# A change to a kernel

A Trainium2 kernel in Tile for eight cores. Each change is traced through the code before it is run; then its result is given, and at the end why.

## The inputs

From the reference program:

~~~python
kernel_name = 'mk_macaron_d2_jaxref_r8_aea6db'
~~~

The reference program's inputs, by name, type and shape, before any split over the cores:

~~~text
L0_attn_x: bfloat16 [8, 512, 128]
L0_attn_Wq: bfloat16 [128, 128]
L0_attn_bq: bfloat16 [128]
L0_attn_Wk: bfloat16 [128, 128]
L0_attn_bk: bfloat16 [128]
L0_attn_Wv: bfloat16 [128, 128]
L0_attn_bv: bfloat16 [128]
L0_attn_Wl: bfloat16 [128, 128]
L0_attn_bl: bfloat16 [128]
L0_attn_Wo: bfloat16 [128, 128]
L0_attn_bo: bfloat16 [128]
L0_ffn_w_router: bfloat16 [128, 8]
L0_ffn_w1: bfloat16 [8, 128, 512]
L0_ffn_b1: bfloat16 [8, 512]
L0_ffn_w2: bfloat16 [8, 512, 128]
L0_ffn_b2: bfloat16 [8, 128]
L1_attn_W_in: bfloat16 [128, 512]
L1_attn_W_conv: bfloat16 [256, 1, 3]
L1_attn_W_xproj: bfloat16 [256, 96]
L1_attn_W_dt: bfloat16 [64, 256]
L1_attn_b_dt: bfloat16 [256]
L1_attn_W_out: bfloat16 [256, 128]
L1_attn_ln_g: bfloat16 [256]
L1_attn_ln_b: bfloat16 [256]
L1_ffn_router_w: bfloat16 [128, 16]
L1_ffn_gate_w: bfloat16 [16, 128, 64]
L1_ffn_up_w: bfloat16 [16, 128, 64]
L1_ffn_down_w: bfloat16 [16, 64, 128]
L1_ffn_shared_gate_w: bfloat16 [128, 128]
L1_ffn_shared_up_w: bfloat16 [128, 128]
L1_ffn_shared_down_w: bfloat16 [128, 128]
~~~

## The kernel

This version passes the check below.

~~~python
import concourse.bass as bass
from concourse import mybir
from concourse.masks import make_identity
AF = mybir.ActivationFunctionType
ALU = mybir.AluOpType
AX = mybir.AxisListType
f32 = mybir.dt.float32
bf = mybir.dt.bfloat16
i32 = mybir.dt.int32
f32r = mybir.dt.float32r
T = 512
E = 128
def input_shard_spec():
    return {"L0_attn_x": (("core_a", "core_b", "hbm"), None, None)}
class K:
    def __init__(self, tc, ins, outs):
        self.tc, self.nc, self.ins, self.outs = tc, tc.nc, ins, outs
    def load(self):
        nc, ins, w = self.nc, self.ins, self.wp
        self.x_in = []
        for h in range(2):
            t = w.tile([128, 2, E], bf, name=f"x_in{h}")
            nc.sync.dma_start(out=t[:], in_=ins["L0_attn_x"][0, h * 256:(h + 1) * 256].rearrange("(p u) e -> p u e", u=2))
            self.x_in.append(t)
        self.b1r = w.tile([1, 8, 512], bf, name="b1r")
        nc.scalar.dma_start(out=self.b1r[:], in_=ins["L0_ffn_b1"].rearrange("(o i) h -> o i h", o=1))
        self.wr0 = w.tile([128, 8], bf, name="wr0")
        nc.scalar.dma_start(out=self.wr0[:], in_=ins["L0_ffn_w_router"][:, :])
        self.b2 = w.tile([8, 128], bf, name="b2")
        nc.scalar.dma_start(out=self.b2[:], in_=ins["L0_ffn_b2"][:, :])
        self.w1, self.w2 = [], []
        for q in range(4):
            a = w.tile([128, 2, 512], bf, name=f"w1_{q}")
            nc.sync.dma_start(out=a[:], in_=ins["L0_ffn_w1"][2 * q:2 * q + 2].rearrange("i p h -> p i h"))
            b = w.tile([128, 2, 4, 128], bf, name=f"w2_{q}")
            nc.sync.dma_start(out=b[:], in_=ins["L0_ffn_w2"][2 * q:2 * q + 2].rearrange("i (c p) e -> p i c e", p=128))
            for j in range(2):
                self.w1.append(a[:, j, :])
                self.w2.append(b[:, j])
    def load_rest(self):
        nc, ins, w = self.nc, self.ins, self.wp
        aw = self.aw = {}
        for n in ("Wq", "Wk", "Wv", "Wl", "Wo"):
            aw[n] = w.tile([128, 128], bf, name=n)
            nc.gpsimd.dma_start(out=aw[n][:], in_=ins["L0_attn_" + n][:, :])
        brow = self.brow = w.tile([1, 5, 128], bf, name="brow")
        for j, n in enumerate(("bq", "bk", "bv", "bl", "bo")):
            nc.sync.dma_start(out=brow[:, j, :], in_=ins["L0_attn_" + n].rearrange("(o e) -> o e", o=1))
        self.wr1 = w.tile([128, 16], bf, name="wr1")
        nc.gpsimd.dma_start(out=self.wr1[:], in_=ins["L1_ffn_router_w"][:, :])
        self.gw = w.tile([128, 18, 64], bf, name="gw")
        self.uw = w.tile([128, 18, 64], bf, name="uw")
        self.dw = w.tile([128, 9, 128], bf, name="dw")
        nc.sync.dma_start(out=self.gw[:, 0:16, :], in_=ins["L1_ffn_gate_w"].rearrange("i h f -> h i f"))
        nc.sync.dma_start(out=self.gw[:, 16:18, :], in_=ins["L1_ffn_shared_gate_w"].rearrange("h (i f) -> h i f", f=64))
        nc.sync.dma_start(out=self.uw[:, 0:16, :], in_=ins["L1_ffn_up_w"].rearrange("i h f -> h i f"))
        nc.sync.dma_start(out=self.uw[:, 16:18, :], in_=ins["L1_ffn_shared_up_w"].rearrange("h (i f) -> h i f", f=64))
        nc.sync.dma_start(out=self.dw[:, 0:8, :], in_=ins["L1_ffn_down_w"].rearrange("(q i) f h -> (i f) q h", i=2))
        nc.sync.dma_start(out=self.dw[:, 8, :], in_=ins["L1_ffn_shared_down_w"][:, :])
        self.win = w.tile([128, 512], bf, name="win")
        nc.sync.dma_start(out=self.win[:], in_=ins["L1_attn_W_in"][:, :])
        self.wcv = w.tile([128, 256, 3], bf, name="wcv")
        nc.sync.dma_start(out=self.wcv[:], in_=ins["L1_attn_W_conv"].rearrange("(o d) i k -> o d (i k)", o=1).broadcast_to([128, 256, 3]))
        self.wxp = w.tile([128, 2, 96], bf, name="wxp")
        nc.sync.dma_start(out=self.wxp[:], in_=ins["L1_attn_W_xproj"].rearrange("(c p) j -> p c j", p=128))
        self.wdt = w.tile([64, 256], bf, name="wdt")
        nc.sync.dma_start(out=self.wdt[:], in_=ins["L1_attn_W_dt"][:, :])
        vrow = self.vrow = w.tile([6, 128], bf, name="vrow")
        for j, n in enumerate(("b_dt", "ln_g", "ln_b")):
            nc.sync.dma_start(out=vrow[2 * j:2 * j + 2, :], in_=ins["L1_attn_" + n].rearrange("(c p) -> c p", p=128))
        self.wout = w.tile([128, 2, 128], bf, name="wout")
        nc.sync.dma_start(out=self.wout[:], in_=ins["L1_attn_W_out"].rearrange("(c p) e -> p c e", p=128))
    def consts(self):
        nc, w = self.nc, self.wp
        self.idf = w.tile([128, 128], f32, name="idf")
        make_identity(nc, self.idf[:])
        self.idb = w.tile([128, 128], bf, name="idb")
        nc.vector.tensor_copy(self.idb[:], self.idf[:])
        self.ones = w.tile([128, 128], bf, name="ones")
        nc.gpsimd.memset(self.ones[:], 1.0)
        self.nmean = w.tile([128, 128], bf, name="nmean")
        nc.gpsimd.memset(self.nmean[:], -1.0 / 128)
        self.pmean = w.tile([1, 128], bf, name="pmean")
        nc.gpsimd.memset(self.pmean[:], 1.0 / 128)
        self.mhalf = w.tile([128, 2], f32, name="mhalf")
        nc.vector.memset(self.mhalf[:], -0.5)
        self.epsc = w.tile([128, 1], f32, name="epsc")
        nc.vector.memset(self.epsc[:], 1e-5)
        self.wr0f = w.tile([128, 8], f32, name="wr0f")
        nc.vector.tensor_copy(self.wr0f[:], self.wr0[:])
        self.w1p = [w.tile([128, 512], bf, name=f"w1p{i}") for i in range(8)]
    def fold_b1(self, i):
        nc = self.nc
        pw = self.mid.tile([128, 512], f32, name="pw1", tag="mid")
        nc.tensor.matmul(pw[:], self.nmean[:], self.w1[i], start=True, stop=False)
        nc.tensor.matmul(pw[:], self.pmean[:], self.b1r[:, i, :], start=False, stop=True)
        nc.vector.tensor_tensor(self.w1p[i][:], pw[:], self.w1[i], ALU.add)
    def prep_attn(self):
        nc, w, aw = self.nc, self.wp, self.aw
        pt = self.mid.tile([128, 2, 128], bf, name="pt", tag="mid")
        nc.tensor.transpose(pt[:, 0, :], aw["Wk"][:], self.idb[:])
        nc.tensor.transpose(pt[:, 1, :], aw["Wv"][:], self.idb[:])
        wt = w.tile([128, 2, 128], bf, name="wkvT")
        nc.vector.tensor_copy(wt[:], pt[:])
        pw = self.mid.tile([128, 2, 128], f32, name="pw", tag="mid")
        for j in range(2):
            nc.tensor.matmul(pw[:, j, :], wt[:, j, :], aw["Wl"][:], start=True, stop=True)
        self.wkr = w.tile([128, 128], f32r, name="wkr")
        nc.vector.tensor_copy(self.wkr[:], pw[:, 0, :])
        self.wv = w.tile([128, 128], f32r, name="wvv")
        nc.vector.tensor_copy(self.wv[:], pw[:, 1, :])
        self.wor = w.tile([128, 128], f32r, name="wor")
        nc.gpsimd.tensor_copy(self.wor[:], aw["Wo"][:])
        self.wqr = w.tile([128, 128], f32r, name="wqr")
        nc.gpsimd.tensor_copy(self.wqr[:], aw["Wq"][:])
        one = self.ones[0:1, 0:1]
        pc = self.mid.tile([128, 3], f32, name="pc", tag="mid")
        for j in range(3):
            nc.tensor.matmul(pc[:, j:j + 1], self.brow[:, j, :], one, start=True, stop=True)
        bc = w.tile([128, 3], bf, name="bcol")
        nc.vector.tensor_copy(bc[:], pc[:])
        pk = self.mid.tile([128, 1], f32, name="pk", tag="mid")
        nc.tensor.matmul(pk[:], aw["Wl"][:], bc[:, 1:2], start=True, stop=False)
        nc.tensor.matmul(pk[:], self.brow[:, 3, :], one, start=False, stop=True)
        self.bqk = w.tile([128, 2], f32, name="bqk")
        nc.vector.tensor_copy(self.bqk[:, 0:1], pc[:, 0:1])
        nc.vector.tensor_copy(self.bqk[:, 1:2], pk[:])
        pv = self.mid.tile([128, 2, 128], f32, name="pv", tag="mid")
        nc.tensor.matmul(pv[:, 0, :], bc[:, 2:3].broadcast_to([128, 128]), aw["Wl"][:], start=True, stop=False)
        nc.tensor.matmul(pv[:, 0, :], self.ones[0:1, :], self.brow[:, 3, :], start=False, stop=True)
        nc.tensor.matmul(pv[:, 1, :], self.ones[0:1, :], self.brow[:, 4, :], start=True, stop=True)
        self.bvo = w.tile([128, 2, 128], f32, name="bvo")
        nc.vector.tensor_copy(self.bvo[:], pv[:])
        self.hm = w.tile([128, 4], f32, name="hm")
        nc.vector.tensor_reduce(self.hm[:], self.idf[:].rearrange("p (g i d) -> p i g d", i=4, d=8), axis=AX.XY, op=ALU.add)
    def prep_ffn1(self):
        nc, w = self.nc, self.wp
        self.wr1f = w.tile([128, 16], f32, name="wr1f")
        nc.gpsimd.tensor_copy(self.wr1f[:], self.wr1[:])
        self.sel = w.tile([16, 16, 64], bf, name="sel")
        nc.gpsimd.tensor_copy(self.sel[:], self.idf[:16, 0:16].unsqueeze(2).broadcast_to([16, 16, 64]))
    def prep_mamba(self):
        nc, w = self.nc, self.wp
        self.wc3 = w.tile([128, 3, 256], f32r, name="wc3")
        for k in range(3):
            nc.gpsimd.tensor_tensor(self.wc3[:, k, :], self.win[:, 0:256], self.wcv[:, :, k], ALU.mult)
        self.wzr = w.tile([128, 256], f32r, name="wzr")
        nc.gpsimd.tensor_copy(self.wzr[:], self.win[:, 256:512])
        self.onr = w.tile([128, 128], f32r, name="onr")
        nc.gpsimd.tensor_copy(self.onr[:], self.ones[:])
        px = self.mid.tile([64, 2, 128], bf, name="px", tag="mid")
        for c in range(2):
            nc.tensor.transpose(px[:, c, :], self.wxp[:, c, 0:64], self.idb[:])
        wxT = w.tile([64, 2, 128], bf, name="wxT")
        nc.vector.tensor_copy(wxT[:], px[:])
        pw = self.mid.tile([128, 2, 256], f32, name="pw2", tag="mid")
        for c in range(2):
            nc.tensor.matmul(pw[:, c, :], wxT[:, c, :], self.wdt[:], start=True, stop=True)
        self.wdc = w.tile([128, 2, 256], f32r, name="wdc")
        nc.vector.tensor_copy(self.wdc[:], pw[:])
        bs = w.tile([128, 2], f32, name="bs")
        nc.vector.tensor_reduce(bs[:], self.wxp[:, :, 64:80], axis=AX.X, op=ALU.add)
        cm = w.tile([128, 2], f32, name="cm")
        nc.vector.tensor_reduce(cm[:], self.wxp[:, :, 80:96], axis=AX.X, op=ALU.add)
        nc.vector.tensor_scalar(cm[:], cm[:], 1.0 / 16, None, ALU.mult)
        self.wB = w.tile([128, 2, 128], f32r, name="wB")
        self.wC = w.tile([128, 2, 8, 16], f32r, name="wC")
        for c in range(2):
            nc.vector.tensor_scalar(self.wB[:, c, :], self.ones[:], bs[:, c:c + 1], 1.0 / 256, ALU.mult, ALU.mult)
            nc.vector.tensor_scalar(self.wC[:, c], self.wxp[:, c, 80:96].unsqueeze(1).broadcast_to([128, 8, 16]), cm[:, c:c + 1], None, ALU.subtract)
        pv = self.mid.tile([128, 6], bf, name="pvr", tag="mid")
        nc.tensor.transpose(pv[:], self.vrow[:], self.idb[:6, :6])
        self.vc = w.tile([128, 6], f32, name="vc")
        nc.vector.tensor_copy(self.vc[:], pv[:])
    def ln(self, x):
        nc = self.nc
        s = self.sm
        st = s.tile([128, 2, 6], f32, name="st")
        mv = s.tile([128, 2, 2], f32, name="mv")
        for u in range(2):
            nc.vector.bn_stats(st[:, u, :], x[:, u, :])
        for u in range(2):
            nc.vector.bn_aggr(mv[:, u, :], st[:, u, :])
        v = s.tile([128, 2], f32, name="v")
        nc.vector.tensor_scalar(v[:], mv[:, :, 1], 1e-5, None, ALU.add)
        y = s.tile([128, 2], f32, name="rstd")
        nc.gpsimd.tensor_tensor(y[:], v[:], self.mhalf[:], ALU.pow)
        xn = self.act.tile([128, 2, E], f32, name="xnf")
        for u in range(2):
            nc.vector.tensor_scalar(xn[:, u, :], x[:, u, :], mv[:, u, 0:1], y[:, u:u + 1], ALU.subtract, ALU.mult)
        return xn
    def transposed(self, xn):
        pt = self.mid.tile([128, 256], f32, name="pxT", tag="mid")
        for u in range(2):
            self.nc.tensor.transpose(pt[:, u * 128:(u + 1) * 128], xn[:, u, :], self.idf[:])
        return pt
    def router(self, xTf, wr, n, half):
        nc, s = self.nc, self.sm
        pl = self.mid.tile([128, 2, n], f32, name="pl", tag="mid")
        for u in range(2):
            nc.tensor.matmul(pl[:, u, :], xTf[:, u * 128:(u + 1) * 128], wr[:], start=True, stop=True)
        m8 = s.tile([128, 2, 8], f32, name="m8")
        for u in range(2):
            nc.vector.max(m8[:, u, :], pl[:, u, :])
        d = s.tile([128, 2, n], f32, name=f"d{n}")
        nc.vector.tensor_tensor(d[:], pl[:], m8[:, :, 0:1].broadcast_to([128, 2, n]), ALU.subtract)
        mk = s.tile([128, 2, n], f32, name=f"mk{n}")
        nc.vector.tensor_tensor(mk[:], pl[:], m8[:, :, 1:2].broadcast_to([128, 2, n]), ALU.is_ge)
        yield 1
        th = s.tile([128, 2, n], f32, name=f"th{n}")
        nc.scalar.activation(th[:], d[:], AF.Tanh, scale=0.5)
        den = s.tile([128, 2, n], f32, name=f"den{n}")
        nc.vector.tensor_scalar(den[:], th[:], -1.0, 1.0, ALU.mult, ALU.add)
        rd = s.tile([128, 2, n], f32, name=f"rd{n}")
        nc.vector.reciprocal(rd[:], den[:])
        ex = s.tile([128, 2, n], f32, name=f"ex{n}")
        nc.vector.scalar_tensor_tensor(ex[:], th[:], 1.0, rd[:], ALU.add, ALU.mult)
        sm = s.tile([128, 2], f32, name="esum")
        nc.vector.tensor_reduce(sm[:], ex[:], axis=AX.X, op=ALU.add)
        nc.vector.scalar_tensor_tensor(mk[:], mk[:], half, ex[:], ALU.mult, ALU.mult)
        rs = s.tile([128, 2], f32, name="ers")
        nc.vector.reciprocal(rs[:], sm[:])
        c = s.tile([128, 2, n], f32, name=f"c{n}")
        nc.vector.tensor_tensor(c[:], mk[:], rs[:].unsqueeze(2).broadcast_to([128, 2, n]), ALU.mult)
        yield 2
        pc = self.mid.tile([n, 256], f32, name="pcT", tag="mid")
        for u in range(2):
            nc.tensor.transpose(pc[:, u * 128:(u + 1) * 128], c[:, u, :], self.idf[:])
        cT = s.tile([n, 256], bf, name=f"cT{n}")
        nc.vector.tensor_copy(cT[:], pc[:])
        yield 1
        return c, cT
    def ffn0(self, fold):
        nc = self.nc
        st = [None, None]
        def pre(h, x):
            xn = self.ln(x)
            yield 3
            pt = self.transposed(xn)
            xT = self.act.tile([128, 256], bf, name="xT1")
            nc.vector.tensor_scalar(xT[:], pt[:], 1.0, None, ALU.add)
            xTf = self.act.tile([128, 256], f32, name="xTf")
            nc.scalar.copy(xTf[:], pt[:])
            st[h] = [xT, None, None]
            yield 1
            c, cT = yield from self.router(xTf, self.wr0f, 8, 0.5)
            pb = self.mid.tile([128, 2, 128], f32, name="pb2", tag="mid")
            for u in range(2):
                nc.tensor.matmul(pb[:, u, :], cT[:, u * 128:(u + 1) * 128], self.b2[:], start=True, stop=True)
            acc = self.res.tile([128, 2, E], f32, name="acc")
            nc.vector.tensor_tensor(acc[:], pb[:], x[:], ALU.add)
            st[h] = [xT, c, acc]
        def unit(h, i):
            d = {}
            def head():
                self.need(lambda: st[h] is not None)
                xT = st[h][0]
                if fold and h == 0 and i + 2 < 8:
                    self.fold_b1(i + 2)
                d["h"] = hh = self.hp.tile([128, 4, 256], bf, name="h")
                ph = self.big.tile([128, 4, 256], f32, name="ph", tag="big")
                for ch in range(4):
                    nc.tensor.matmul(ph[:, ch, :], self.w1p[i][:, ch * 128:(ch + 1) * 128], xT[:], start=True, stop=True)
                nc.scalar.activation(hh[:], ph[:], AF.Gelu_apprx_tanh)
            def tail():
                self.need(lambda: st[h][1] is not None)
                xT, c, acc = st[h]
                hh = d["h"]
                po = self.mid.tile([128, 2, 128], f32, name="po", tag="mid")
                for u in range(2):
                    for ch in range(4):
                        nc.tensor.matmul(po[:, u, :], hh[:, ch, u * 128:(u + 1) * 128], self.w2[i][:, ch, :], start=(ch == 0), stop=(ch == 3))
                for u in range(2):
                    nc.vector.scalar_tensor_tensor(acc[:, u, :], po[:, u, :], c[:, u, i:i + 1], acc[:, u, :], ALU.mult, ALU.add)
            return head, tail
        return pre, lambda h: [unit(h, i) for i in range(8)], self.now(lambda h: st[h][2])
    def attn(self):
        nc = self.nc
        qms, kTs, vas, xbs, os = [None] * 2, [None] * 2, [None] * 2, [None] * 2, [None] * 2
        sc = 1.0 / (8.0 ** 0.5)
        def pre(h, x):
            xn = self.ln(x)
            yield 3
            pt = self.transposed(xn)
            xT = self.act.tile([128, 256], f32r, name="xTr")
            nc.vector.tensor_copy(xT[:], pt[:])
            yield 1
            pqk = self.mid.tile([128, 2, 256], f32, name="pqk", tag="mid")
            nc.tensor.matmul(pqk[:, 0, :], self.wqr[:], xT[:], start=True, stop=True)
            nc.tensor.matmul(pqk[:, 1, :], self.wkr[:], xT[:], start=True, stop=True)
            kT = self.one.tile([128, 256], f32r, name=f"kT{h}")
            nc.scalar.activation(kT[:], pqk[:, 1, :], AF.Identity, bias=self.bqk[:, 1:2])
            qm = self.one.tile([128, 4, 256], f32r, name=f"qm{h}")
            for i in range(4):
                nc.vector.tensor_scalar(qm[:, i, :], pqk[:, 0, :], self.bqk[:, 0:1], self.hm[:, i:i + 1], ALU.add, ALU.mult)
            pv = self.mid.tile([128, 2, 128], f32, name="pvv", tag="mid")
            for u in range(2):
                nc.tensor.matmul(pv[:, u, :], xT[:, u * 128:(u + 1) * 128], self.wv[:], start=True, stop=True)
            vf = self.act.tile([128, 2, 16, 8], f32, name="vf")
            nc.vector.tensor_tensor(vf[:], pv[:].rearrange("p n (h d) -> p n h d", d=8),
                                    self.bvo[:, 0:1, :].rearrange("p o (h d) -> p o h d", d=8).broadcast_to([128, 2, 16, 8]), ALU.add)
            va = self.one.tile([128, 2, 16, 17], bf, name=f"va{h}")
            nc.gpsimd.memset(va[:, :, :, 16:17], 1.0)
            nc.vector.tensor_copy(va[:, :, :, 0:8], vf[:])
            nc.gpsimd.tensor_tensor(va[:, :, :, 8:16], vf[:], va[:, :, :, 0:8], ALU.subtract)
            xb = self.res.tile([128, 2, E], f32, name="xb")
            nc.gpsimd.tensor_tensor(xb[:], x[:], self.bvo[:, 1:2, :].broadcast_to([128, 2, E]), ALU.add)
            qms[h], kTs[h], vas[h], xbs[h] = qm, kT, va, xb
        def units(qh):
            order = [(i, kh, g) for ip in (0, 2) for kh in range(2) for i in (ip, ip + 1) for g in range(2)]
            pos, started, d = {}, set(), {}
            def unit(i, kh, g):
                def head():
                    self.need(lambda: vas[kh] is not None and vas[qh] is not None)
                    ps = self.big.tile([128, 2, 2, 256], f32, name="ps", tag="big")
                    for k in range(2):
                        for j in range(2):
                            r = 32 * (2 * g + j)
                            nc.tensor.matmul(ps[:, j, k, :], kTs[kh][r:r + 32, k * 128:(k + 1) * 128], qms[qh][r:r + 32, i, :], start=True, stop=True)
                    p = self.pp.tile([128, 2, 2, 256], bf, name="p")
                    nc.scalar.activation(p[:], ps[:], AF.Exp, scale=sc)
                    d[i, kh, g] = p
                def tail():
                    if os[qh] is None:
                        os[qh] = self.act.tile([128, 2, 4, 4, 8], f32, name="o")
                    if i not in pos:
                        pos[i] = self.mid.tile([128, 2, 4, 17], f32, name="pav", tag="mid")
                    po, o, p = pos[i], os[qh], d[i, kh, g]
                    for j in range(2):
                        hj = 2 * g + j
                        for k in range(2):
                            for u in range(2):
                                nc.tensor.matmul(po[:, u, hj, :], p[:, j, k, u * 128:(u + 1) * 128], vas[kh][:, k, 4 * hj + i, :],
                                                 start=i not in started, stop=(kh == 1 and k == 1), skip_group_check=True)
                                started.add(i)
                    if kh == 1 and g == 1:
                        rc = self.sm.tile([128, 2, 4], f32, name="rc")
                        nc.vector.reciprocal(rc[:], po[:, :, :, 16])
                        num = self.sm.tile([128, 2, 4, 8], f32, name="num")
                        for u in range(2):
                            nc.vector.tensor_reduce(num[:, u], po[:, u, :, 0:16].rearrange("p j (s d) -> p j d s", s=2), axis=AX.X, op=ALU.add)
                        nc.vector.tensor_tensor(o[:, :, :, i, :], num[:], rc[:].unsqueeze(3).broadcast_to([128, 2, 4, 8]), ALU.mult)
                return head, tail
            return [unit(*k) for k in order]
        def post(qh):
            o = os[qh]
            yield 1
            pt = self.mid.tile([128, 2, 128], f32, name="poT", tag="mid")
            for u in range(2):
                nc.tensor.transpose(pt[:, u, :], o[:, u].rearrange("p j i d -> p (j i d)"), self.idf[:])
            oT = self.act.tile([128, 2, 128], f32r, name="oT")
            nc.vector.tensor_copy(oT[:], pt[:])
            yield 1
            pr = self.mid.tile([128, 2, 128], f32, name="pr", tag="mid")
            for u in range(2):
                nc.tensor.matmul(pr[:, u, :], oT[:, u, :], self.wor[:], start=True, stop=True)
            xo = self.res.tile([128, 2, E], f32, name="xo")
            nc.vector.tensor_tensor(xo[:], pr[:], xbs[qh][:], ALU.add)
            return xo
        return pre, units, post
    def ffn1(self):
        nc = self.nc
        st = [None, None]
        def pre(h, x):
            xn = self.ln(x)
            yield 3
            pt = self.transposed(xn)
            xT = self.act.tile([128, 256], bf, name="xT2")
            nc.scalar.copy(xT[:], pt[:])
            xTf = self.act.tile([128, 256], f32, name="xTf")
            nc.vector.tensor_copy(xTf[:], pt[:])
            st[h] = [xT, None, None, None, x]
            yield 1
            c, cT = yield from self.router(xTf, self.wr1f, 16, 0.5)
            st[h][2] = cT
        def units(h):
            first = [True]
            def unit(us):
                d = {}
                n = len(us)
                def head():
                    self.need(lambda: st[h] is not None and (us == [8] or st[h][2] is not None))
                    xT, _, cT, _, x = st[h]
                    pg = self.big.tile([128, 2, 2, 256], f32, name="pg", tag="big")
                    for k, u in enumerate(us):
                        nc.tensor.matmul(pg[:, 0, k, :], self.gw[:, 2 * u:2 * u + 2, :], xT[:], start=True, stop=True)
                    for k, u in enumerate(us):
                        nc.tensor.matmul(pg[:, 1, k, :], self.uw[:, 2 * u:2 * u + 2, :], xT[:], start=True, stop=True)
                    sg = self.pp.tile([128, 2, 256], bf, name="sg")
                    nc.scalar.activation(sg[:, 0:n], pg[:, 0, 0:n], AF.Silu)
                    d["it"] = it = self.pp.tile([128, 2, 256], bf, name="it")
                    if us == [8]:
                        nc.vector.scalar_tensor_tensor(it[:, 0], pg[:, 1, 0], 0.5, sg[:, 0], ALU.mult, ALU.mult)
                    else:
                        pc = self.mid.tile([128, 2, 256], f32, name="pcb", tag="mid")
                        for k, u in enumerate(us):
                            nc.tensor.matmul(pc[:, k, :], self.sel[:, 2 * u:2 * u + 2, :], cT[:], start=True, stop=True)
                        cb = self.pp.tile([128, 2, 256], bf, name="cb")
                        nc.scalar.copy(cb[:], pc[:])
                        t1 = self.pp.tile([128, 2, 256], bf, name="t1")
                        nc.vector.tensor_tensor(t1[:], pg[:, 1], sg[:], ALU.mult)
                        (nc.gpsimd if us[0] in (0, 4) else nc.vector).tensor_tensor(it[:], t1[:], cb[:], ALU.mult)
                def tail():
                    if st[h][3] is None:
                        st[h][3] = self.mid.tile([128, 2, 128], f32, name="pd", tag="mid")
                    pd = st[h][3]
                    for k, u in enumerate(us):
                        for v in range(2):
                            nc.tensor.matmul(pd[:, v, :], d["it"][:, k, v * 128:(v + 1) * 128], self.dw[:, u, :],
                                             start=first[0], stop=(u == 7), skip_group_check=True)
                            first[0] = False
                return head, tail
            return [unit(us) for us in ([8], [0, 1], [2, 3], [4, 5], [6, 7])]
        def post(h):
            xo = self.res.tile([128, 2, E], f32, name="xo1")
            self.nc.vector.tensor_tensor(xo[:], st[h][3][:], st[h][4][:], ALU.add)
            return xo
        return pre, units, self.now(post)
    def mamba_stage(self):
        nc = self.nc
        xs, out = [None, None], []
        box = {}
        def pre(h, x):
            if h == 0:
                box["xT"] = xT = self.one.tile([128, T + 2], f32r, name="xTp")
                nc.gpsimd.memset(xT[:, 0:1].bitcast(f32), 0.0)
                nc.gpsimd.memset(xT[:, T + 1:T + 2].bitcast(f32), 0.0)
            xT = box["xT"]
            xn = self.ln(x)
            yield 3
            pt = self.transposed(xn)
            nc.vector.tensor_copy(xT[:, 1 + 256 * h:257 + 256 * h].rearrange("e (p u) -> e u p", u=2), pt[:].rearrange("e (u p) -> e u p", u=2))
            xs[h] = x
        def units(h):
            def go():
                self.need(lambda: xs[1] is not None)
                out.extend(self.mamba(box["xT"], xs))
            return [(go, lambda: None)] if h == 0 else []
        return pre, units, self.now(lambda h: out[h])
    def mamba(self, xT, x):
        nc = self.nc
        px = self.big.tile([128, 2, T], f32, name="pxs", tag="big")
        for c in range(2):
            for k in range(3):
                nc.tensor.matmul(px[:, c, :], self.wc3[:, k, c * 128:(c + 1) * 128], xT[:, k:k + T], start=(k == 0), stop=(k == 2))
        xs = self.one.tile([128, 2, T], f32r, name="xs")
        nc.scalar.activation(xs[:], px[:], AF.Silu)
        pz = self.big.tile([128, 2, T], f32, name="pz", tag="big")
        for c in range(2):
            nc.tensor.matmul(pz[:, c, :], self.wzr[:, c * 128:(c + 1) * 128], xT[:, 1:T + 1], start=True, stop=True)
        sz = self.one.tile([128, 2, T], bf, name="sz")
        nc.scalar.activation(sz[:], pz[:], AF.Silu)
        pdt = self.big.tile([128, 2, T], f32, name="pdt", tag="big")
        for m in range(2):
            for c in range(2):
                nc.tensor.matmul(pdt[:, m, :], self.wdc[:, c, m * 128:(m + 1) * 128], xs[:, c, :], start=(c == 0), stop=(c == 1))
        dt = self.one.tile([128, 2, T], f32r, name="dt")
        for m in range(2):
            nc.scalar.activation(dt[:, m, :], pdt[:, m, :], AF.Softplus, bias=self.vc[:, m:m + 1])
        psd = self.mid.tile([128, T], f32, name="psd", tag="mid")
        for m in range(2):
            nc.tensor.matmul(psd[:], self.onr[:], dt[:, m, :], start=(m == 0), stop=(m == 1))
        dec = self.one.tile([128, T], f32, name="dec")
        nc.scalar.activation(dec[:], psd[:], AF.Exp, scale=-1.0 / 256)
        pB = self.mid.tile([128, T], f32, name="pB", tag="mid")
        for c in range(2):
            nc.tensor.matmul(pB[:], self.wB[:, c, :], xs[:, c, :], start=(c == 0), stop=(c == 1))
        pM = self.mid.tile([128, T], f32, name="pM", tag="mid")
        for c in range(2):
            nc.tensor.matmul(pM[:], self.onr[:], xs[:, c, :], start=(c == 0), stop=(c == 1))
        bsb = self.one.tile([128, T], f32, name="bsb")
        nc.vector.tensor_copy(bsb[:], pB[:])
        bx = self.one.tile([128, T], f32, name="bx")
        nc.vector.tensor_tensor(bx[:], pM[:], bsb[:], ALU.mult)
        S = self.one.tile([128, T], f32, name="S")
        nc.vector.tensor_tensor_scan(S[:], dec[:], bx[:], 0.0, ALU.mult, ALU.add)
        pC = self.mid.tile([128, T], f32, name="pC", tag="mid")
        for c in range(2):
            nc.tensor.matmul(pC[:], self.wC[:, c], xs[:, c, :], start=(c == 0), stop=(c == 1))
        yc = self.one.tile([128, T], f32, name="yc")
        nc.vector.tensor_tensor(yc[:], pC[:], S[:], ALU.mult)
        sq = self.one.tile([128, T], f32r, name="sq")
        nc.vector.tensor_tensor(sq[:], yc[:], yc[:], ALU.mult)
        pV = self.mid.tile([128, T], f32, name="pV", tag="mid")
        nc.tensor.matmul(pV[:], self.onr[:], sq[:], start=True, stop=True)
        lv = self.one.tile([128, T], f32, name="lv")
        nc.scalar.activation(lv[:], pV[:], AF.Ln, scale=1.0 / 128, bias=self.epsc[:])
        rs = self.one.tile([128, T], f32, name="rsd")
        nc.scalar.activation(rs[:], lv[:], AF.Exp, scale=-0.5)
        yn = self.one.tile([128, T], bf, name="yn")
        nc.vector.tensor_tensor(yn[:], yc[:], rs[:], ALU.mult)
        yf = self.one.tile([128, 2, T], bf, name="yf")
        for c in range(2):
            yg = self.one.tile([128, T], bf, name="yg")
            nc.vector.tensor_scalar(yg[:], yn[:], self.vc[:, 2 + c:3 + c], self.vc[:, 4 + c:5 + c], ALU.mult, ALU.add)
            nc.vector.tensor_tensor(yf[:, c, :], yg[:], sz[:, c, :], ALU.mult)
        out = []
        for h in range(2):
            po = self.mid.tile([128, 2, 128], f32, name="pmo", tag="mid")
            for u in range(2):
                for c in range(2):
                    nc.tensor.matmul(po[:, u, :], yf[:, c, 256 * h:256 * h + 256].rearrange("d (p u) -> d u p", u=2)[:, u], self.wout[:, c, :], start=(c == 0), stop=(c == 1))
            xo = self.res.tile([128, 2, E], f32, name="xom")
            nc.vector.tensor_tensor(xo[:], po[:], x[h][:], ALU.add)
            out.append(xo)
        return out
    def run(self):
        tc, nc = self.tc, self.nc
        with (
            tc.sbuf_pool(name="wp", bufs=1) as self.wp,
            tc.sbuf_pool(name="sm", bufs=3) as self.sm,
            tc.sbuf_pool(name="act", bufs=2) as self.act,
            tc.sbuf_pool(name="one", bufs=1) as self.one,
            tc.sbuf_pool(name="res", bufs=4) as self.res,
            tc.sbuf_pool(name="hp", bufs=3) as self.hp,
            tc.sbuf_pool(name="pp", bufs=3) as self.pp,
            tc.psum_pool(name="big", bufs=2) as self.big,
            tc.psum_pool(name="mid", bufs=4) as self.mid,
        ):
            self.load()
            self.consts()
            self.load_rest()
            x = []
            for h in range(2):
                t = self.res.tile([128, 2, E], f32, name="x0")
                nc.vector.tensor_copy(t[:], self.x_in[h][:])
                x.append(t)
            stages = [
                (lambda: [self.fold_b1(i) for i in range(2)], self.ffn0(True)),
                (self.prep_attn, self.attn()),
                (lambda: None, self.ffn0(False)),
                (self.prep_ffn1, self.ffn1()),
                (self.prep_mamba, self.mamba_stage()),
                (lambda: None, self.ffn1()),
            ][:globals().get("STAGE", 6)]
            self.bg = []
            with tc.manual_schedule(engines={mybir.EngineType.PE, mybir.EngineType.Activation}):
                self.drive(stages, x)
    def now(self, f):
        def gen(*a):
            return f(*a)
            yield
        return gen
    def tick(self, force=False):
        for b in list(self.bg):
            if force or b[1] <= 1:
                try:
                    b[1] = next(b[0])
                except StopIteration:
                    self.bg.remove(b)
            else:
                b[1] -= 1
    def need(self, cond):
        while not cond():
            assert self.bg
            self.tick(True)
    def drive(self, stages, x):
        stages[0][0]()
        pend = []
        def spawn(g):
            self.bg.append([g, 0])
        def chain(n, h):
            xo = yield from stages[n][1][2](h)
            if n + 1 < len(stages):
                yield from stages[n + 1][1][0](h, xo)
            else:
                self.send(h, xo)
        for h in range(2):
            spawn(stages[0][1][0](h, x[h]))
        for n, (_, (pre, units, post)) in enumerate(stages):
            for h in range(2):
                us = units(h)
                for k, (head, tail) in enumerate(us):
                    head()
                    pend.append(tail)
                    while len(pend) > 1:
                        pend.pop(0)()
                    self.tick()
                    if n + 1 < len(stages) and h == 0 and k == len(us) // 2:
                        stages[n + 1][0]()
                last = pend.pop() if pend else (lambda: None)
                pend.append(lambda last=last, n=n, h=h: (last(), spawn(chain(n, h))))
                if len(us) < 2 or n + 1 == len(stages) or len(stages[n + 1][1][1](0)) == 1:
                    while pend:
                        pend.pop(0)()
            if len(us) < 2:
                pass
        while pend:
            pend.pop(0)()
        while self.bg:
            self.tick(True)
    def send(self, h, x):
        tc, nc = self.tc, self.nc
        ob = self.wp.tile([128, 2 * E], bf, name=f"ob{h}")
        nc.vector.tensor_copy(ob[:], x[:].rearrange("p n e -> p (n e)"))
        every = self.wp.tile([128, 8, 2 * E], bf, name=f"every{h}")
        with tc.collective(replica_groups=[list(range(8))], shared_outs=[every[:]], sems=1) as cc:
            (recv,) = cc.sems
            cc.remote_dma_broadcast_einops(every[:], ob[:], remote_sem=recv, repeat="R p f -> S p R f")
            cc.wait_inc(recv, 16, acquire=[every[:]])
        nc.sync.dma_start(out=self.outs[0][:, h * 256:(h + 1) * 256].rearrange("b (p u) e -> p b (u e)", u=2), in_=every[:])
def kernel(tc, ins, outs):
    K(tc, ins, outs).run()
~~~

## The check

Each version is built for the chip and then run in the instruction-level simulator with its race detector on. The run must end, and the outputs must be finite and agree with the reference within bounds. A version can fail by a data race, a semaphore race, a deadlock, NaN or inf, wrong values, a read of memory that it has not written, or a refusal by the build. The simulator fills memory that was never written with NaN and refuses most reads of bytes that still belong to an earlier tile. Tile gives a tile its slot at its first write; tiles of one tag take their slots in the order in which the code first writes them, while other ready work may be reordered; a deadlock over slots is found when the kernel is built.

## Change 1, to the kernel above

~~~diff
--- before.py
+++ after.py
@@ -10,6 +10,7 @@
 f32r = mybir.dt.float32r
 T = 512
 E = 128
+LIMIT = 75.0
 def input_shard_spec():
     return {"L0_attn_x": (("core_a", "core_b", "hbm"), None, None)}
 class K:
@@ -131,6 +132,11 @@
         nc.tensor.matmul(pv[:, 1, :], self.ones[0:1, :], self.brow[:, 4, :], start=True, stop=True)
         self.bvo = w.tile([128, 2, 128], f32, name="bvo")
         nc.vector.tensor_copy(self.bvo[:], pv[:])
+        h8 = w.tile([128, 16], f32, name="h8")
+        nc.vector.tensor_reduce(h8[:], self.idf[:].rearrange("p (g d) -> p g d", d=8), axis=AX.X, op=ALU.add)
+        self.bone = w.tile([128, 16, 8], bf, name="bone")
+        nc.vector.tensor_copy(self.bone[:], h8[:].unsqueeze(2).broadcast_to([128, 16, 8]))
+        self.nmax = w.tile([128, 2, 2], f32, name="nmax")
         self.hm = w.tile([128, 4], f32, name="hm")
         nc.vector.tensor_reduce(self.hm[:], self.idf[:].rearrange("p (g i d) -> p i g d", i=4, d=8), axis=AX.XY, op=ALU.add)
     def prep_ffn1(self):
@@ -278,6 +284,35 @@
         nc = self.nc
         qms, kTs, vas, xbs, os = [None] * 2, [None] * 2, [None] * 2, [None] * 2, [None] * 2
         sc = 1.0 / (8.0 ** 0.5)
+        nrm, flag = [False] * 2, []
+        def exact(qh):
+            o = os[qh]
+            for hd in range(16):
+                j, i = hd // 4, hd % 4
+                r = 32 * j
+                for u in range(2):
+                    ps = self.big.tile([128, 2, 256], f32, name="psx", tag="big")
+                    for kh in range(2):
+                        nc.tensor.matmul(ps[:, kh, :], qms[qh][r:r + 32, i, u * 128:(u + 1) * 128], kTs[kh][r:r + 32, :], start=True, stop=True)
+                    m = self.sm.tile([128, 1], f32, name="mrow")
+                    nc.vector.tensor_reduce(m[:], ps[:], axis=AX.XY, op=ALU.max)
+                    nb = self.sm.tile([128, 1], f32, name="nrow")
+                    nc.vector.tensor_scalar(nb[:], m[:], -sc, None, ALU.mult)
+                    p = self.pp.tile([128, 4, 128], bf, name="px")
+                    nc.scalar.activation(p[:].rearrange("q a k -> q (a k)"), ps[:].rearrange("q a k -> q (a k)"), AF.Exp, scale=sc, bias=nb[:])
+                    pt = self.mid.tile([128, 4, 128], bf, name="ptx", tag="mid")
+                    for a in range(4):
+                        nc.tensor.transpose(pt[:, a, :], p[:, a, :], self.idb[:])
+                    pT = self.pp.tile([128, 4, 128], bf, name="pTx")
+                    nc.vector.tensor_copy(pT[:], pt[:])
+                    po = self.mid.tile([128, 17], f32, name="pox", tag="mid")
+                    for a in range(4):
+                        nc.tensor.matmul(po[:], pT[:, a, :], vas[a // 2][:, a % 2, hd, :], start=(a == 0), stop=(a == 3))
+                    rc = self.sm.tile([128, 1], f32, name="rcx")
+                    nc.vector.reciprocal(rc[:], po[:, 16:17])
+                    num = self.sm.tile([128, 8], f32, name="numx")
+                    nc.vector.tensor_reduce(num[:], po[:, 0:16].rearrange("p (s d) -> p d s", s=2), axis=AX.X, op=ALU.add)
+                    nc.vector.tensor_scalar(o[:, u, j, i, :], num[:], rc[:], None, ALU.mult)
         def pre(h, x):
             xn = self.ln(x)
             yield 3
@@ -293,6 +328,9 @@
             qm = self.one.tile([128, 4, 256], f32r, name=f"qm{h}")
             for i in range(4):
                 nc.vector.tensor_scalar(qm[:, i, :], pqk[:, 0, :], self.bqk[:, 0:1], self.hm[:, i:i + 1], ALU.add, ALU.mult)
+            sq = self.act.tile([128, 2, 256], bf, name="sqqk")
+            nc.scalar.activation(sq[:, 0, :], pqk[:, 0, :], AF.Square, bias=self.bqk[:, 0:1])
+            nc.gpsimd.tensor_tensor(sq[:, 1, :], kT[:].bitcast(f32), kT[:].bitcast(f32), ALU.mult)
             pv = self.mid.tile([128, 2, 128], f32, name="pvv", tag="mid")
             for u in range(2):
                 nc.tensor.matmul(pv[:, u, :], xT[:, u * 128:(u + 1) * 128], self.wv[:], start=True, stop=True)
@@ -306,6 +344,25 @@
             xb = self.res.tile([128, 2, E], f32, name="xb")
             nc.gpsimd.tensor_tensor(xb[:], x[:], self.bvo[:, 1:2, :].broadcast_to([128, 2, E]), ALU.add)
             qms[h], kTs[h], vas[h], xbs[h] = qm, kT, va, xb
+            yield 1
+            pn = self.mid.tile([128, 2, 256], f32, name="pn", tag="mid")
+            nc.tensor.matmul(pn[:], self.bone[:], sq[:], start=True, stop=True)
+            nc.vector.tensor_reduce(self.nmax[:, :, h], pn[:], axis=AX.X, op=ALU.max)
+            nrm[h] = True
+            if all(nrm):
+                mx = self.sm.tile([128, 2], f32, name="mxqk")
+                nc.vector.tensor_tensor(mx[:], self.nmax[:, :, 0], self.nmax[:, :, 1], ALU.max)
+                pr = self.sm.tile([128, 1], f32, name="prqk")
+                nc.vector.tensor_tensor(pr[:], mx[:, 0:1], mx[:, 1:2], ALU.mult)
+                yield 1
+                pp = self.mid.tile([1, 128], f32, name="ppqk", tag="mid")
+                nc.tensor.transpose(pp[:], pr[:], self.idf[:])
+                bm = self.sm.tile([1, 1], f32, name="bm")
+                nc.vector.tensor_reduce(bm[:], pp[:], axis=AX.X, op=ALU.max)
+                fl = self.sm.tile([1, 1], i32, name="fl")
+                nc.vector.tensor_scalar(fl[:], bm[:], LIMIT * LIMIT / (sc * sc), None, ALU.is_gt)
+                yield 2
+                flag.append(nc.values_load(fl[:], min_val=0, max_val=1, skip_runtime_bounds_check_because="the result of a comparison"))
         def units(qh):
             order = [(i, kh, g) for ip in (0, 2) for kh in range(2) for i in (ip, ip + 1) for g in range(2)]
             pos, started, d = {}, set(), {}
@@ -345,6 +402,9 @@
         def post(qh):
             o = os[qh]
             yield 1
+            self.need(lambda: flag)
+            with self.tc.If(flag[0] > 0):
+                exact(qh)
             pt = self.mid.tile([128, 2, 128], f32, name="poT", tag="mid")
             for u in range(2):
                 nc.tensor.transpose(pt[:, u, :], o[:, u].rearrange("p j i d -> p (j i d)"), self.idf[:])
~~~

### Trace

1. The diff, in order.
- `LIMIT = 75.0`.
- `prep_attn`: `h8` [128,16] f32, `bone` [128,16,8] bf16 and `nmax` [128,2,2] f32, all in `wp`.
- `exact(qh)`: PSUM tiles `psx` (tag `big`), `ptx` and `pox` (tag `mid`); SBUF tiles `px`, `pTx`, `mrow`, `nrow`, `rcx`, `numx`; it writes `o`.
- `pre`: `sqqk` in `act`, one ScalarE write and one GpSimd write.
- `pre`, after `qms[h], ... = qm, kT, va, xb`: `pn`, `nmax[:, :, h]`, then for the second half `mxqk`, `prqk`, `ppqk`, `bm`, `fl` and `values_load`.
- `post`: a `need` and a `tc.If` around `exact`.

2. Constants. `h8` sums `idf` over groups of 8 columns, so partition p holds 1 at column p//8. `bone` repeats each entry 8 times, giving a [128,128] block matrix of 8x8 ones. All of `h8` is written before the copy. `nmax` has no write here; `[:, :, 0]` and `[:, :, 1]` are written by the two halves, and both must precede the read. The read sits behind `if all(nrm)`, and each `nrm[h] = True` follows that half's reduce in program order. No unwritten element is read.

3. Operands of the norm. `sq[:, 0, :]` is Square(pqk + bq) on ScalarE, which may read PSUM. `sq[:, 1, :]` is a GpSimd product of `kT`, bitcast to f32, and `kT` is in SBUF; the Trainium skill's PSUM page bars GpSimd only from PSUM. Does the matmul read a half-written `sq`? Both halves are full 256 columns, and Tile tracks both writers. `pn` is 2x256 f32 = 2048 bytes, exactly one bank, with 512 output columns, the limit. The matmul sums each head's 8 squares, and the reduction over X leaves [128,2], the shape of `nmax[:, :, h]`.

4. Flag. `mx` takes the elementwise maximum over halves, and `pr` the product of the q and k maxima per partition, hence per head. `pr` [128,1] f32 transposes to `pp` [1,128] f32 through `idf`, with matching dtype. `bm` reduces it to one value. The threshold is 5625 / (1/8) = 45000. The `is_gt` result is 0 or 1, exact in i32, inside `min_val=0, max_val=1`. `fl` is written before `values_load` in traced order, so the load carries a dependency on VectorE.

5. Could `need(lambda: flag)` run while `flag` is empty? That would call `tick(True)` inside a generator that `tick` is already running, and `next` on it would raise. Count the ticks. `order` has 16 units; units 0 to 3 have kh=0 and unit 4 has kh=1, so its head requires `vas[1]`. At the latest, pre(1) stands at its `yield 1` there. The tick of unit 4 reaches `nrm[1]`, the next tick passes the second `yield 1`, and `yield 2` costs two more: `flag` is filled around unit 8. Half 0 set its `nrm` earlier or supplies the same tail itself. `post(0)` is spawned only after the last tail of qh=0, during unit 0 of qh=1. The condition is therefore true at once and no nested tick occurs. For `post(1)` it is true also.

6. Slots at the first `If`. Unit 0 of qh=1: the head runs, the old lambda runs the last tail and spawns the chain, the tick runs `post(0)` to `yield 1`. Unit 1: the head, then tail 0 opens one `pav`, then the tick enters the `If`. One `mid` slot of four is held by `pav` i=0, whose later matmuls lie after the block. Does `exact` need more than the other three? Its first trip uses `ptx` and `pox`. `ptx` ends at the copy to `pTx`, `pox` at the reduce into `numx`; the second trip can use the third slot and then the released ones. The last trip, hd=15, u=1, has the same count. `big` has two slots; the Exp of `ps` was issued before the block, and `psx` is released by its own max and Exp. No cycle forms.

7. The second `If`, in stage 2. Do background generators hold `mid` tiles across yields? In `ffn0`, `pxT`, `pl`, `pcT` and `pb2` are all read before the next yield; `po` lives inside one tail. All four slots can come free. `with self.tc.If` contains no yield, so no foreign unit is traced inside the block.

8. PSUM banks within `exact`. `psx` is [128,2,256] f32 = 2 KiB, one bank; both kh matmuls use the same row range r:r+32. Could two row tiles write one bank at once, the case Tile's queue order does not cover? The row changes only with j, with a new `psx` tile, and a reused slot waits for the former tile's readers. `ptx` is 4x128 bf16 = 1 KiB, with a dtype matching `p`. The four transposes accumulate nothing, and `pox` has its own tile with start at a=0.

9. Values if the branch runs. hd = 4j+i, r = 32j, matching `vas[kh][:, k, 4 * hj + i, :]`. Column block a of `p` is kh=a//2, k=a%2, matching `vas[a // 2][:, a % 2, hd, :]`. The row maximum includes all 512 keys, so Exp is at most 1. Column 16 is the sum of p, and the two value parts are added through `s`. Every `o[:, u, j, i, :]` is replaced. If the branch is skipped, `o` keeps the former results; it was fully written by four `i` values in the tails before `post`. Either path leaves defined data.

10. Lifetimes. `qm`, `kT` and `va` are in `one` under per-half names, written once, so they survive to exact(1). `o` has two slots for two halves. Tags `mrow`, `px` and the rest are new and do not displace others. SBUF growth is about 9 KiB per partition (`px` and `pTx` 3 KiB each, `sqqk` 2 KiB, small rest).

11. Is the conditional safe for semaphores when skipped? Tile supports `If` without `Else` and schedules the block as one unit, with its waits generated. How `manual_schedule` treats such a block is not printed; no line shows a conflict, as the program order on PE and ScalarE is consistent.

12. Weighing. The riskiest new access is the conditional rewrite of `o` with `mid` slots shared with an open `pav`; three free slots and the in-block readers close it. The nested-generator danger is closed by the tick count. The residual doubt is the `If` under the manual schedule. The forecast is a pass.

Verdict before the run: it passes the check (chance of passing: 73 in 100).

### Result

The version deadlocked.

~~~text
concourse.bass_interp.DeadlockException: Deadlock detected!
Tile ptx_1102 (needed by I-1092, BassTileConditionalBlock from kernel.py::406) is waiting for a slot of tag 'mid' of pool 'mid' (bufs=4); only 1 of that tag's slots is held (by pav_1083), but this control-flow block can't start until as many are free as its body uses.
If the tiles on a line above must be live at the same time, raise bufs= for their tag or give some of them another tag.
Core 0, ins I-1926, InstMatmult from kernel.py::410 deadlocked waiting for instruction I-1586, InstTensorScalarPtr from kernel.py::315 to complete in instruction I-1926
Core 0, ins I-1926, InstMatmult from kernel.py::410 deadlocked waiting for instruction I-1638, InstTensorScalarPtr from kernel.py::315 to complete in instruction I-1926
Core 0, ins I-1926, InstMatmult from kernels/tile_ow
~~~

## Trying a fix

The message puts the fault at the `If` of line 406: `ptx_1102` waits for tag `mid`, `pav_1083` holds one of the four slots, and the block starts only when as many are free as its body uses. `exact` creates `ptx` and `pox` in each of 16 x 2 trips, 64 `mid` tiles, so likely its demand is counted as all four slots; three are free. Tail 0 of `units(1)` opens `pav` just before `post(0)` enters the block, and its later matmuls follow the block, so neither can go first. Step 6 counted only tiles live together. The two tile lines inside the loop set it off. The body must ask for at most three slots. PSUM's eight banks are already shared out (big 4, mid 4), so another tag has no room. The cut last line adds nothing used here.

~~~diff
--- before.py
+++ after.py
@@ -288,4 +288,6 @@
         def exact(qh):
             o = os[qh]
+            pt = self.mid.tile([128, 4, 128], bf, name="ptx", tag="mid")
+            po = self.mid.tile([128, 17], f32, name="pox", tag="mid")
             for hd in range(16):
                 j, i = hd // 4, hd % 4
@@ -301,10 +303,8 @@
                     p = self.pp.tile([128, 4, 128], bf, name="px")
                     nc.scalar.activation(p[:].rearrange("q a k -> q (a k)"), ps[:].rearrange("q a k -> q (a k)"), AF.Exp, scale=sc, bias=nb[:])
-                    pt = self.mid.tile([128, 4, 128], bf, name="ptx", tag="mid")
                     for a in range(4):
                         nc.tensor.transpose(pt[:, a, :], p[:, a, :], self.idb[:])
                     pT = self.pp.tile([128, 4, 128], bf, name="pTx")
                     nc.vector.tensor_copy(pT[:], pt[:])
-                    po = self.mid.tile([128, 17], f32, name="pox", tag="mid")
                     for a in range(4):
                         nc.tensor.matmul(po[:], pT[:, a, :], vas[a // 2][:, a % 2, hd, :], start=(a == 0), stop=(a == 3))
~~~

Each call of `exact` now makes two `mid` tiles, so its block asks for two slots beside the one of `pav`: three of four. Every trip rewrites `ptx` and `pox` after their readers, an order that Tile tracks, and `start=(a == 0)` restarts the sum. Memory does not grow. `psx` may ask for both `big` slots, but no `big` tile is used across the block. The remaining risk is a later fault of the conditional under the manual schedule. Chance of passing: 82 in 100.

The patched version passed the check.

The run confirms that the build now orders both `If` blocks and that the outputs pass; the patched version was not run on a chip. It does not show whether the arm was taken, so the values from `exact` are not proven. The patch cures the fault and keeps the whole change. It gives up at most the overlap of one trip's `pox` with the next trip's. No other printed place needs mending.

## Why change 1 failed

The deciding rule comes from the message: a control-flow block is placed whole, so it can start only when all the slots that its body has yet to take, for tiles first written in it, are free together, and a slot that its own trips would pass on does not count beforehand. Under the `manual_schedule` line the later `pav` matmuls cannot come before the block, because PE and Activation keep the written order. The original kernel interleaves its `pav` with other `mid` tiles safely: it has no block, so each tile claims its slot alone.

On a chip. The build stops while the instructions are being ordered, so no program exists and nothing reaches a chip.

The trace in hindsight. Step 6 went wrong. It found the right state, "One `mid` slot of four is held by `pav` i=0, whose later matmuls lie after the block", then followed the slots trip by trip. It assumed without checking that the body takes slots one at a time after it has started. Step 12's "three free slots and the in-block readers close it" repeats the error.

Step 7 considered whether all four slots could come free, but only for the second `If`; the same test at the first fails. Step 11's "no line shows a conflict" is false: the consistent program order on PE keeps the later `pav` matmuls behind the block. Step 5's "around unit 8" is slightly late: unit 4's `need` and the ticks that follow fill `flag` at unit 7, which leaves its conclusion intact. The passing run of the patched version also answers the doubt of step 12: the conditional is accepted under the manual schedule once its slots fit.

To carry over. When a `tc.If` body creates tiles in a loop, count the slots its tag needs for the whole block before it starts, and look for a tile of that tag opened before the block whose last use cannot be placed before it, as when that use is traced after the block on a manually ordered engine.
